# A change to a kernel

A Trainium2 kernel in raw Bass. Each change is traced through the code before it is run; then its result is given, and at the end why.

## The kernel

This version passes the check below.

~~~python
import concourse.bass as bass
from concourse import mybir
from contextlib import ExitStack
P = 128
def rectangles(n):
    room = -(-n * (n - 1) // 2 // P) * P
    for rows in range(n, 0, -1):
        found, j1, at = [], n, 0
        while j1 > 1:
            for r in range(min(rows, j1 - 1), 0, -1):
                rest = (j1 - r) * (j1 - r - 1) // 2
                left, step = j1 - r - 1, max(r - 1, 1)
                least = (left // step) * step * (step - 1) // 2
                if at + r * (j1 - 1) + rest + least <= room:
                    break
            found.append((j1 - r, j1, at))
            at += r * (j1 - 1)
            j1 -= r
        if at <= room:
            return found, room
    raise ValueError(n)
def dlrm_tower(nc, ids, dense, tables, w_dense, w_pairs, b1, w2, b2, w3, out):
    fp32, int32 = mybir.dt.float32, mybir.dt.int32
    ACT, ALU = mybir.ActivationFunctionType, mybir.AluOpType
    B, D = dense.shape
    F = len(tables)
    N = F + 1
    H1, H2 = w2.shape[1] * P, w2.shape[2]
    M1, M2 = H1 // P, H2 // P
    TILES = B // P
    SIDES = 2
    STEPS = TILES // SIDES
    SB = SIDES * P
    RECTANGLES, PLACES = rectangles(N)
    C = PLACES // P
    Q = 4
    GROUPS = [range(q, min(q + Q, N)) for q in range(0, N, Q)]
    NT = 3
    S = 32
    visits = [(side, q) for side in range(SIDES) for q in range(len(GROUPS))]
    per_bank = [len(range(k, len(visits), NT)) for k in range(NT)]
    def visit(side, q):
        n = side * len(GROUPS) + q
        return n % NT, n // NT
    def on_scalar(q):
        return q % 2 == 0
    ctx = ExitStack()
    with ctx:
        def sb(name, shape, dt=fp32):
            return ctx.enter_context(nc.sbuf_tensor(name, shape, dt))
        def pb(name):
            return ctx.enter_context(nc.psum_tensor(name, [P, 512], fp32))
        def sem(name):
            return ctx.enter_context(nc.semaphore(name))
        idx = [sb(f"idx{s}", [P, F], int32) for s in range(SIDES)]
        rows = [sb(f"rows{s}", [P, N, D]) for s in range(SIDES)]
        featT = [sb(f"featT{s}", [P, P * N + S]) for s in range(SIDES)]
        square = sb("square", [P, N - 1, S])
        pairs = sb("pairs", [P, PLACES])
        pairsT = sb("pairsT", [P, C, SB])
        denseT = sb("denseT", [P, SB])
        hid1 = sb("hid1", [P, M1, SB])
        hid2 = sb("hid2", [P, M2, SB])
        y_row = sb("y_row", [1, B])
        ident = sb("ident", [P, P])
        wd_parts = sb("wd_parts", [P, 2, H1])
        wd = sb("wd", [P, H1])
        wp = sb("wp", [P, C, H1])
        w2s = sb("w2s", [P, M1, H2])
        w3s = sb("w3s", [P, M2])
        b1s = sb("b1s", [P, M1])
        b2s = sb("b2s", [P, M2])
        bankT = [pb(f"bankT{k}") for k in range(NT)]
        gram = ctx.enter_context(nc.psum_tensor("gram", [P, S, S], fp32))
        bankZ = pb("bankZ")
        bankH = [pb(f"bankH{k}") for k in range(2)]
        idx_loaded = [sem(f"idx_loaded{s}") for s in range(SIDES)]
        gathers_begun = sem("gathers_begun")
        dense_loaded = [sem(f"dense_loaded{s}") for s in range(SIDES)]
        rows_loaded = [[sem(f"rows_loaded{s}_{q}") for q in range(len(GROUPS))] for s in range(SIDES)]
        rows_used = [sem(f"rows_used{s}") for s in range(SIDES)]
        bankT_full = [sem(f"bankT_full{k}") for k in range(NT)]
        bankT_free = [sem(f"bankT_free{k}") for k in range(NT)]
        ident_zero = sem("ident_zero")
        ident_ready = sem("ident_ready")
        slack_ready = sem("slack_ready")
        weights_loaded = sem("weights_loaded")
        dense_parts_loaded = sem("dense_parts_loaded")
        wd_ready = sem("wd_ready")
        gram_full = sem("gram_full")
        square_ready = sem("square_ready")
        pairs_ready = sem("pairs_ready")
        bankZ_full = sem("bankZ_full")
        pairsT_ready = sem("pairsT_ready")
        bankH_full = [sem(f"bankH_full{k}") for k in range(2)]
        hid1_ready = sem("hid1_ready")
        hid2_ready = sem("hid2_ready")
        y_taken = sem("y_taken")
        y_stored = sem("y_stored")
        ids_t = ids.rearrange("(t p) f -> t p f", p=P)
        dense_t = dense.rearrange("(t p) d -> t p d", p=P)
        block = ctx.enter_context(nc.Block())
        def by_sample(side):
            return featT[side][:, 0:P * N].rearrange("p (b n) -> p b n", n=N)
        @block.sync
        def _(sp):
            with sp.Fori(0, STEPS) as i:
                for side in range(SIDES):
                    sp.wait_ge(rows_used[side], i + 1)
                    t = i * SIDES + side
                    sp.dma_start(idx[side][:, :], ids_t[bass.ds(t, 1), :, :].rearrange("a p f -> p (a f)"))\
                      .then_inc(idx_loaded[side], 16)
                    sp.dma_start(rows[side][:, 0, :], dense_t[bass.ds(t, 1), :, :].rearrange("a p d -> p (a d)"))\
                      .then_inc(dense_loaded[side], 16)
            sp.wait_ge(y_taken, STEPS + 1)
            sp.dma_start(out.rearrange("b a -> a b"), y_row[:, :]).then_inc(y_stored, 16)
            sp.wait_ge(y_stored, 16)
        @block.gpsimd
        def _(pool):
            nc.gpsimd.memset(ident[:, :], 0.0).then_inc(ident_zero, 1)
            pool.wait_ge(ident_zero, 1)
            nc.gpsimd.affine_select(out=ident[:, :], in_=ident[:, :], compare_op=ALU.not_equal, fill=1.0,
                                    base=0, pattern=[[-1, P]], channel_multiplier=1).then_inc(ident_ready, 1)
            with pool.Fori(0, STEPS) as i:
                for side in range(SIDES):
                    pool.wait_ge(idx_loaded[side], i * 16 + 16)
                    nc.gpsimd.sem_inc(gathers_begun, 1)
                    for q, group in enumerate(GROUPS):
                        for slot in group:
                            if slot:
                                f = slot - 1
                                nc.gpsimd.indirect_dma_start(
                                    rows[side][:, slot, :], None, tables[f][:, :],
                                    bass.IndirectOffsetOnAxis(ap=idx[side][:, f:f + 1], axis=0),
                                ).then_inc(rows_loaded[side][q], 16)
        @block.tensor
        def _(pe):
            for side in range(SIDES):
                nc.tensor.sem_inc(rows_used[side], 1)
            pe.wait_ge(ident_ready, 1)
            pe.wait_ge(slack_ready, SIDES)
            pe.wait_ge(weights_loaded, 5 * 16)
            pe.wait_ge(wd_ready, 1)
            def transpose_group(i, side, q):
                k, before = visit(side, q)
                gathered = len([slot for slot in GROUPS[q] if slot])
                pe.wait_ge(rows_loaded[side][q], (i + 1) * (16 * gathered))
                if q == 0:
                    pe.wait_ge(dense_loaded[side], (i + 1) * 16)
                pe.wait_ge(bankT_free[k], i * per_bank[k] + before + 1)
                for n, slot in enumerate(GROUPS[q]):
                    last = nc.tensor.transpose(bankT[k][:, n * P:(n + 1) * P], rows[side][:, slot, :], ident[:, :])
                last.then_inc(bankT_full[k], 1)
            def products(i, side):
                for k in range(NT):
                    of_bank = [n for n, (s, _) in enumerate(visits) if s <= side and n % NT == k]
                    pe.wait_ge(bankT_free[k], i * per_bank[k] + len(of_bank) + 1)
                x = featT[side]
                for g in range(S):
                    for a in range(P // S):
                        at = (a * S + g) * N
                        last = nc.tensor.matmul(gram[a * S:(a + 1) * S, g, 0:N - 1], x[:, at:at + S],
                                                x[:, at + 1:at + N], start=True, stop=True)
                        if g == a == 0:
                            last.then_inc(rows_used[side], 1)
                last.then_inc(gram_full, 1)
            def transpose_pairs(i, side):
                pe.wait_ge(pairs_ready, i * SIDES + side + 1)
                if side:
                    pe.wait_ge(pairsT_ready, i * SIDES + side)
                for c in range(C):
                    last = nc.tensor.transpose(bankZ[:, c * P:(c + 1) * P], pairs[:, c * P:(c + 1) * P], ident[:, :])
                last.then_inc(bankZ_full, 1)
            def layer1(i, half):
                for m in (2 * half, 2 * half + 1):
                    o = bankH[half][:, (m % 2) * SB:(m % 2 + 1) * SB]
                    w = slice(m * P, (m + 1) * P)
                    nc.tensor.matmul(o, wd[:, w], denseT[:, :], start=True, stop=False)
                    for c in range(C):
                        last = nc.tensor.matmul(o, wp[:, c, w], pairsT[:, c, :], start=False, stop=c == C - 1)
                last.then_inc(bankH_full[half], 1)
            with pe.Fori(0, STEPS) as i:
                for q in range(len(GROUPS)):
                    transpose_group(i, 0, q)
                products(i, 0)
                transpose_group(i, 1, 0)
                transpose_group(i, 1, 1)
                transpose_pairs(i, 0)
                for q in range(2, len(GROUPS)):
                    transpose_group(i, 1, q)
                products(i, 1)
                transpose_pairs(i, 1)
                pe.wait_ge(pairsT_ready, i * SIDES + SIDES)
                layer1(i, 0)
                pe.wait_ge(y_taken, i + 1)
                layer1(i, 1)
                pe.wait_ge(hid1_ready, i * 2 + 2)
                for m in range(M2):
                    for c in range(M1):
                        last = nc.tensor.matmul(bankH[0][:, m * SB:(m + 1) * SB], w2s[:, c, m * P:(m + 1) * P],
                                                hid1[:, c, :], start=c == 0, stop=c == M1 - 1)
                last.then_inc(bankH_full[0], 1)
                pe.wait_ge(hid2_ready, i + 1)
                for c in range(M2):
                    last = nc.tensor.matmul(bankH[1][0:1, 0:SB], w3s[:, c:c + 1], hid2[:, c, :],
                                            start=c == 0, stop=c == M2 - 1)
                last.then_inc(bankH_full[1], 1)
        def copy_out(i, eng, copy, side, q):
            k, before = visit(side, q)
            eng.wait_ge(bankT_full[k], i * per_bank[k] + before + 1)
            group = GROUPS[q]
            src = bankT[k][:, 0:len(group) * P].rearrange("p (n b) -> p n b", b=P)
            dst = by_sample(side)[:, :, group[0]:group[-1] + 1].rearrange("p b n -> p n b")
            copy(dst, src).then_inc(bankT_free[k], 1)
        @block.scalar
        def _(act):
            nc.scalar.sem_inc(y_taken, 1)
            act.dma_start(wd_parts[:, :, :], w_dense).then_inc(dense_parts_loaded, 16)
            for dst, src in ((wp[:, :, :], w_pairs), (w2s[:, :, :], w2), (w3s[:, :], w3),
                             (b1s[:, :], b1), (b2s[:, :], b2)):
                act.dma_start(dst, src).then_inc(weights_loaded, 16)
            act.wait_ge(weights_loaded, 5 * 16)
            def pairs_out(i, side):
                act.wait_ge(bankZ_full, i * SIDES + side + 1)
                nc.scalar.copy(pairsT[:, :, side * P:(side + 1) * P],
                               bankZ[:, 0:C * P].rearrange("p (c b) -> p c b", b=P)).then_inc(pairsT_ready, 1)
            with act.Fori(0, STEPS) as i:
                for side in range(SIDES):
                    for q in range(len(GROUPS)):
                        if on_scalar(q):
                            if q == 0:
                                k, before = visit(side, q)
                                act.wait_ge(bankT_full[k], i * per_bank[k] + before + 1)
                                nc.scalar.copy(denseT[:, side * P:(side + 1) * P], bankT[k][:, 0:P])
                            copy_out(i, act, nc.scalar.copy, side, q)
                        if side == 1 and q == 1:
                            pairs_out(i, 0)
                pairs_out(i, 1)
                for half in range(2):
                    act.wait_ge(bankH_full[half], i * 2 + 1)
                    for m in (2 * half, 2 * half + 1):
                        last = nc.scalar.activation(hid1[:, m, :], bankH[half][:, (m % 2) * SB:(m % 2 + 1) * SB],
                                                    ACT.Relu, bias=b1s[:, m:m + 1])
                    last.then_inc(hid1_ready, 1)
                act.wait_ge(bankH_full[0], i * 2 + 2)
                for m in range(M2):
                    last = nc.scalar.activation(hid2[:, m, :], bankH[0][:, m * SB:(m + 1) * SB],
                                                ACT.Relu, bias=b2s[:, m:m + 1])
                last.then_inc(hid2_ready, 1)
                act.wait_ge(bankH_full[1], i * 2 + 2)
                nc.scalar.copy(y_row[:, bass.ds(i * SB, SB)], bankH[1][0:1, 0:SB]).then_inc(y_taken, 1)
        @block.vector
        def _(dve):
            for k in range(NT):
                nc.vector.sem_inc(bankT_free[k], 1)
            for side in range(SIDES):
                nc.vector.memset(featT[side][:, P * N:P * N + S], 0.0).then_inc(slack_ready, 1)
            dve.wait_ge(dense_parts_loaded, 16)
            nc.vector.tensor_tensor(wd[:, :], wd_parts[:, 0, :], wd_parts[:, 1, :], ALU.add).then_inc(wd_ready, 1)
            with dve.Fori(0, STEPS) as i:
                for side in range(SIDES):
                    for q in range(len(GROUPS)):
                        if not on_scalar(q):
                            copy_out(i, dve, nc.vector.tensor_copy, side, q)
                    dve.wait_ge(gram_full, i * SIDES + side + 1)
                    nc.vector.transpose(square[:, :, :], gram[:, :, 0:N - 1].rearrange("p g j -> p j g"))\
                      .then_inc(square_ready, 1)
                    dve.wait_ge(square_ready, i * SIDES + side + 1)
                    for j0, j1, at in RECTANGLES:
                        width = j1 - 1
                        last = nc.vector.tensor_copy(
                            pairs[:, at:at + (j1 - j0) * width].rearrange("p (j i) -> p j i", i=width),
                            square[:, j0 - 1:j1 - 1, 0:width])
                    last.then_inc(pairs_ready, 1)
_TABLES = [f"tbl_{f}" for f in range(26)]
def kernel(**inputs):
    import numpy as _np
    import concourse.bacc as _bacc
    from concourse import mybir as _mybir
    from concourse.bass_utils import run_bass_kernel_spmd as _run
    dense, ids = _np.asarray(inputs["r_dense_features"]), _np.asarray(inputs["ids"])
    w1, w2, w3 = (_np.asarray(inputs[n]) for n in ("W_top1", "W_top2", "W_top3"))
    d, n, h1, h2 = dense.shape[1], ids.shape[1] + 1, w1.shape[1], w2.shape[1]
    found, places = rectangles(n)
    w_pairs = _np.zeros((places, h1), w1.dtype)
    row = {}
    for i in range(n):
        for j in range(i + 1, n):
            row[i, j] = d + len(row)
    for j0, j1, at in found:
        for j in range(j0, j1):
            for i in range(j):
                w_pairs[at + (j - j0) * (j1 - 1) + i] = w1[row[i, j]]
    w_pairs = w_pairs.reshape(-1, P, h1).transpose(1, 0, 2)
    w_dense = _np.stack([w1[0:d], w1[d + len(row):]], axis=1)
    arrays = {
        "ids": ids, "dense": dense, **{t: _np.asarray(inputs[t]) for t in _TABLES},
        "w_dense": w_dense, "w_pairs": w_pairs,
        "b1": _np.asarray(inputs["b_top1"]).reshape(-1, P).T,
        "w2": w2.reshape(-1, P, h2).transpose(1, 0, 2),
        "b2": _np.asarray(inputs["b_top2"]).reshape(-1, P).T,
        "w3": w3.reshape(-1, P).T,
    }
    nc = _bacc.Bacc("TRN2", target_bir_lowering=False, num_devices=1)
    given = {k: _np.ascontiguousarray(a) for k, a in arrays.items()}
    ap = {k: nc.dram_tensor(f"in_{k}", a.shape, _mybir.dt.from_np(a.dtype), kind="ExternalInput").ap()
          for k, a in given.items()}
    out = nc.dram_tensor("out_y", (dense.shape[0], 1), _mybir.dt.float32, kind="ExternalOutput").ap()
    dlrm_tower(nc, ap["ids"], ap["dense"], [ap[t] for t in _TABLES], ap["w_dense"], ap["w_pairs"],
               ap["b1"], ap["w2"], ap["b2"], ap["w3"], out)
    r = _run(nc, [{f"in_{k}": a for k, a in given.items()}], core_ids=[0])
    return r.results[0]["out_y"]
~~~

## The check

Each version is built for the chip and then run in the instruction-level simulator with its race detector on. The run must end, and the outputs must be finite and agree with the reference within bounds. A version can fail by a data race, a semaphore race, a deadlock, NaN or inf, wrong values, a read of memory that it has not written, or a refusal by the build. The simulator fills memory that was never written with NaN and refuses most reads of bytes that still belong to an earlier tile.

## Change 1, to the kernel above

~~~diff
--- before.py
+++ after.py
@@ -19,12 +19,15 @@
         if at <= room:
             return found, room
     raise ValueError(n)
-def dlrm_tower(nc, ids, dense, tables, w_dense, w_pairs, b1, w2, b2, w3, out):
-    fp32, int32 = mybir.dt.float32, mybir.dt.int32
+def chunk_rows(n_rows):
+    return max(r for r in range(1, P + 1) if n_rows % r == 0)
+def dlrm_tower(nc, cold_ids, hot_ids, dense, cold, hot, w_dense, w_pairs, b1, w2, b2, w3, out):
+    fp32, fp32r, int32 = mybir.dt.float32, mybir.dt.float32r, mybir.dt.int32
     ACT, ALU = mybir.ActivationFunctionType, mybir.AluOpType
     B, D = dense.shape
-    F = len(tables)
-    N = F + 1
+    HOT = len(hot)
+    N = 1 + len(cold) + HOT
+    NC = 1 + len(cold)
     H1, H2 = w2.shape[1] * P, w2.shape[2]
     M1, M2 = H1 // P, H2 // P
     TILES = B // P
@@ -34,14 +37,27 @@
     RECTANGLES, PLACES = rectangles(N)
     C = PLACES // P
     Q = 4
-    GROUPS = [range(q, min(q + Q, N)) for q in range(0, N, Q)]
+    GROUPS = [range(q, min(q + Q, NC)) for q in range(0, NC, Q)]
+    S = 32
+    R = chunk_rows(hot[0].shape[0])
+    CH = [t.shape[0] // R for t in hot]
+    assert all(t.shape[0] % R == 0 for t in hot)
+    OH = 3
+    PER_VISIT = 512 // SB
+    LOTS = [range(h, min(h + PER_VISIT, HOT)) for h in range(0, HOT, PER_VISIT)]
     NT = 3
-    S = 32
-    visits = [(side, q) for side in range(SIDES) for q in range(len(GROUPS))]
-    per_bank = [len(range(k, len(visits), NT)) for k in range(NT)]
-    def visit(side, q):
-        n = side * len(GROUPS) + q
-        return n % NT, n // NT
+    VISITS = [("T", side, q) for side in range(SIDES) for q in range(len(GROUPS))] \
+        + [("hot", 0, m) for m in range(len(LOTS))]
+    per_step = [len(range(k, len(VISITS), NT)) for k in range(NT)]
+    before_loop = [0] * NT
+    for n in range(len(VISITS) - len(LOTS), len(VISITS)):
+        before_loop[n % NT] += 1
+    def visit(i, what, side, q):
+        n = VISITS.index((what, side, q))
+        return n % NT, i * per_step[n % NT] + (before_loop[n % NT] + n // NT)
+    def filled(i, side, q):
+        n = VISITS.index(("T", side, q))
+        return n % NT, i * len(range(n % NT, SIDES * len(GROUPS), NT)) + (n // NT + 1)
     def on_scalar(q):
         return q % 2 == 0
     ctx = ExitStack()
@@ -52,20 +68,27 @@
             return ctx.enter_context(nc.psum_tensor(name, [P, 512], fp32))
         def sem(name):
             return ctx.enter_context(nc.semaphore(name))
-        idx = [sb(f"idx{s}", [P, F], int32) for s in range(SIDES)]
-        rows = [sb(f"rows{s}", [P, N, D]) for s in range(SIDES)]
+        idx = [sb(f"idx{s}", [P, NC - 1], int32) for s in range(SIDES)]
+        rows = [sb(f"rows{s}", [P, NC, D]) for s in range(SIDES)]
         featT = [sb(f"featT{s}", [P, P * N + S]) for s in range(SIDES)]
         square = sb("square", [P, N - 1, S])
         pairs = sb("pairs", [P, PLACES])
-        pairsT = sb("pairsT", [P, C, SB])
-        denseT = sb("denseT", [P, SB])
+        pairsT = [sb(f"pairsT_{x}", [P, C, SB], fp32r) for x in ("high", "low")]
+        denseT = [sb(f"denseT_{x}", [P, SB], fp32r) for x in ("high", "low")]
         hid1 = sb("hid1", [P, M1, SB])
         hid2 = sb("hid2", [P, M2, SB])
         y_row = sb("y_row", [1, B])
         ident = sb("ident", [P, P])
-        wd_parts = sb("wd_parts", [P, 2, H1])
-        wd = sb("wd", [P, H1])
-        wp = sb("wp", [P, C, H1])
+        row_no_int = sb("row_no_int", [P, max(CH)], int32)
+        row_no = sb("row_no", [P, max(CH)])
+        ids_wide = sb("ids_wide", [P, HOT, SB], int32)
+        onehot = [sb(f"onehot{o}", [P, max(CH), SB], fp32r) for o in range(OH)]
+        table = [[sb(f"table{h}_{x}", [P, CH[h], D], fp32r) for x in ("high", "low")] for h in range(HOT)]
+        wd = [sb(f"wd_{x}", [P, H1], fp32r) for x in ("high", "low")]
+        wp = [sb(f"wp_{x}", [P, C, H1], fp32r) for x in ("high", "low")]
+        STAGE = max(2 * H1, max(CH) * D)
+        stage = [sb(f"stage{s}", [P, STAGE]) for s in range(2)]
+        wd_sum = sb("wd_sum", [P, H1])
         w2s = sb("w2s", [P, M1, H2])
         w3s = sb("w3s", [P, M2])
         b1s = sb("b1s", [P, M1])
@@ -83,41 +106,79 @@
         bankT_free = [sem(f"bankT_free{k}") for k in range(NT)]
         ident_zero = sem("ident_zero")
         ident_ready = sem("ident_ready")
+        row_no_counted = sem("row_no_counted")
+        row_no_ready = sem("row_no_ready")
         slack_ready = sem("slack_ready")
-        weights_loaded = sem("weights_loaded")
-        dense_parts_loaded = sem("dense_parts_loaded")
-        wd_ready = sem("wd_ready")
+        small_loaded = sem("small_loaded")
+        staged = [sem(f"staged{s}") for s in range(2)]
+        wd_summed = sem("wd_summed")
+        high_ready = sem("high_ready")
+        split_ready = sem("split_ready")
+        ids_wide_loaded = sem("ids_wide_loaded")
+        onehot_ready = sem("onehot_ready")
+        onehot_used = sem("onehot_used")
         gram_full = sem("gram_full")
         square_ready = sem("square_ready")
         pairs_ready = sem("pairs_ready")
         bankZ_full = sem("bankZ_full")
+        pairsT_high_ready = sem("pairsT_high_ready")
         pairsT_ready = sem("pairsT_ready")
+        denseT_ready = sem("denseT_ready")
         bankH_full = [sem(f"bankH_full{k}") for k in range(2)]
         hid1_ready = sem("hid1_ready")
         hid2_ready = sem("hid2_ready")
         y_taken = sem("y_taken")
         y_stored = sem("y_stored")
-        ids_t = ids.rearrange("(t p) f -> t p f", p=P)
+        ids_t = cold_ids.rearrange("(t p) f -> t p f", p=P)
         dense_t = dense.rearrange("(t p) d -> t p d", p=P)
+        def staged_view(n, parts, width):
+            return stage[n % 2][0:parts, 0:width]
+        SPLITS = []
+        for h in range(HOT):
+            SPLITS.append((hot[h].rearrange("(c p) d -> p c d", p=R),
+                           staged_view(len(SPLITS), R, CH[h] * D).rearrange("p (c d) -> p c d", d=D),
+                           [table[h][x][0:R, :, :] for x in range(2)]))
+        TABLES_SPLIT = len(SPLITS)
+        for c in range(0, C, 2):
+            m = min(2, C - c)
+            SPLITS.append((w_pairs[:, c:c + m, :],
+                           staged_view(len(SPLITS), P, m * H1).rearrange("p (c h) -> p c h", h=H1),
+                           [wp[x][:, c:c + m, :] for x in range(2)]))
+        DENSE_STAGE = len(SPLITS)
+        dense_parts = stage[DENSE_STAGE % 2][:, 0:2 * H1].rearrange("p (a h) -> p a h", a=2)
         block = ctx.enter_context(nc.Block())
         def by_sample(side):
             return featT[side][:, 0:P * N].rearrange("p (b n) -> p b n", n=N)
+        def wait(eng, semaphore, value):
+            if not isinstance(value, int) or value > 0:
+                eng.wait_ge(semaphore, value)
         @block.sync
         def _(sp):
-            with sp.Fori(0, STEPS) as i:
+            def load_tile(i, side):
+                t = i * SIDES + side
+                sp.dma_start(idx[side][:, :], ids_t[bass.ds(t, 1), :, :].rearrange("a p f -> p (a f)"))\
+                  .then_inc(idx_loaded[side], 16)
+                sp.dma_start(rows[side][:, 0, :], dense_t[bass.ds(t, 1), :, :].rearrange("a p d -> p (a d)"))\
+                  .then_inc(dense_loaded[side], 16)
+            def load_ids_wide(i):
+                sp.dma_start(ids_wide[:, :, :], hot_ids[:, bass.ds(i * SB, SB)].partition_broadcast(P))\
+                  .then_inc(ids_wide_loaded, 16)
+            load_tile(0, 0)
+            load_tile(0, 1)
+            load_ids_wide(0)
+            with sp.Fori(0, STEPS - 1) as i:
+                sp.wait_ge(onehot_ready, (i + 1) * HOT)
+                load_ids_wide(i + 1)
                 for side in range(SIDES):
                     sp.wait_ge(rows_used[side], i + 1)
-                    t = i * SIDES + side
-                    sp.dma_start(idx[side][:, :], ids_t[bass.ds(t, 1), :, :].rearrange("a p f -> p (a f)"))\
-                      .then_inc(idx_loaded[side], 16)
-                    sp.dma_start(rows[side][:, 0, :], dense_t[bass.ds(t, 1), :, :].rearrange("a p d -> p (a d)"))\
-                      .then_inc(dense_loaded[side], 16)
+                    load_tile(i + 1, side)
             sp.wait_ge(y_taken, STEPS + 1)
             sp.dma_start(out.rearrange("b a -> a b"), y_row[:, :]).then_inc(y_stored, 16)
             sp.wait_ge(y_stored, 16)
         @block.gpsimd
         def _(pool):
             nc.gpsimd.memset(ident[:, :], 0.0).then_inc(ident_zero, 1)
+            nc.gpsimd.iota(row_no_int[:, :], [[R, max(CH)]], base=0, channel_multiplier=1).then_inc(row_no_counted, 1)
             pool.wait_ge(ident_zero, 1)
             nc.gpsimd.affine_select(out=ident[:, :], in_=ident[:, :], compare_op=ALU.not_equal, fill=1.0,
                                     base=0, pattern=[[-1, P]], channel_multiplier=1).then_inc(ident_ready, 1)
@@ -130,31 +191,37 @@
                             if slot:
                                 f = slot - 1
                                 nc.gpsimd.indirect_dma_start(
-                                    rows[side][:, slot, :], None, tables[f][:, :],
+                                    rows[side][:, slot, :], None, cold[f][:, :],
                                     bass.IndirectOffsetOnAxis(ap=idx[side][:, f:f + 1], axis=0),
                                 ).then_inc(rows_loaded[side][q], 16)
         @block.tensor
         def _(pe):
-            for side in range(SIDES):
-                nc.tensor.sem_inc(rows_used[side], 1)
-            pe.wait_ge(ident_ready, 1)
-            pe.wait_ge(slack_ready, SIDES)
-            pe.wait_ge(weights_loaded, 5 * 16)
-            pe.wait_ge(wd_ready, 1)
+            def hot_rows(i, m):
+                k, before = visit(i, "hot", 0, m)
+                wait(pe, bankT_free[k], before)
+                for h in LOTS[m]:
+                    pe.wait_ge(onehot_ready, (i + 1) * HOT + (h + 1))
+                    o = bankT[k][:, (h - LOTS[m][0]) * SB:(h - LOTS[m][0] + 1) * SB]
+                    hot1 = onehot[h % OH]
+                    for c in range(CH[h]):
+                        for x in range(2):
+                            last = nc.tensor.matmul(o, table[h][x][0:R, c, :], hot1[0:R, c, :],
+                                                    start=c == x == 0, stop=c == CH[h] - 1 and x == 1)
+                    last.then_inc(onehot_used, 1)
             def transpose_group(i, side, q):
-                k, before = visit(side, q)
+                k, before = visit(i, "T", side, q)
                 gathered = len([slot for slot in GROUPS[q] if slot])
-                pe.wait_ge(rows_loaded[side][q], (i + 1) * (16 * gathered))
+                pe.wait_ge(rows_loaded[side][q], i * (16 * gathered) + 16 * gathered)
                 if q == 0:
-                    pe.wait_ge(dense_loaded[side], (i + 1) * 16)
-                pe.wait_ge(bankT_free[k], i * per_bank[k] + before + 1)
+                    pe.wait_ge(dense_loaded[side], i * 16 + 16)
+                wait(pe, bankT_free[k], before)
                 for n, slot in enumerate(GROUPS[q]):
                     last = nc.tensor.transpose(bankT[k][:, n * P:(n + 1) * P], rows[side][:, slot, :], ident[:, :])
                 last.then_inc(bankT_full[k], 1)
             def products(i, side):
+                upto = VISITS.index(("T", side, len(GROUPS) - 1))
                 for k in range(NT):
-                    of_bank = [n for n, (s, _) in enumerate(visits) if s <= side and n % NT == k]
-                    pe.wait_ge(bankT_free[k], i * per_bank[k] + len(of_bank) + 1)
+                    pe.wait_ge(bankT_free[k], i * per_step[k] + (before_loop[k] + len(range(k, upto + 1, NT))))
                 x = featT[side]
                 for g in range(S):
                     for a in range(P // S):
@@ -165,7 +232,7 @@
                             last.then_inc(rows_used[side], 1)
                 last.then_inc(gram_full, 1)
             def transpose_pairs(i, side):
-                pe.wait_ge(pairs_ready, i * SIDES + side + 1)
+                pe.wait_ge(pairs_ready, i * SIDES + (side + 1))
                 if side:
                     pe.wait_ge(pairsT_ready, i * SIDES + side)
                 for c in range(C):
@@ -175,11 +242,31 @@
                 for m in (2 * half, 2 * half + 1):
                     o = bankH[half][:, (m % 2) * SB:(m % 2 + 1) * SB]
                     w = slice(m * P, (m + 1) * P)
-                    nc.tensor.matmul(o, wd[:, w], denseT[:, :], start=True, stop=False)
-                    for c in range(C):
-                        last = nc.tensor.matmul(o, wp[:, c, w], pairsT[:, c, :], start=False, stop=c == C - 1)
+                    blocks = [([wd[x][:, w] for x in range(2)], [denseT[x][:, :] for x in range(2)])]
+                    blocks += [([wp[x][:, c, w] for x in range(2)], [pairsT[x][:, c, :] for x in range(2)])
+                               for c in range(C)]
+                    for n, (weight, value) in enumerate(blocks):
+                        nc.tensor.matmul(o, weight[0], value[0], start=n == 0, stop=False)
+                        nc.tensor.matmul(o, weight[0], value[1], start=False, stop=False)
+                        last = nc.tensor.matmul(o, weight[1], value[0], start=False, stop=n == C)
                 last.then_inc(bankH_full[half], 1)
-            with pe.Fori(0, STEPS) as i:
+            def layer2(i):
+                pe.wait_ge(hid1_ready, i * 2 + 2)
+                for m in range(M2):
+                    for c in range(M1):
+                        last = nc.tensor.matmul(bankH[0][:, m * SB:(m + 1) * SB], w2s[:, c, m * P:(m + 1) * P],
+                                                hid1[:, c, :], start=c == 0, stop=c == M1 - 1)
+                last.then_inc(bankH_full[0], 1)
+            def layer3(i):
+                pe.wait_ge(hid2_ready, i + 1)
+                for c in range(M2):
+                    last = nc.tensor.matmul(bankH[1][0:1, 0:SB], w3s[:, c:c + 1], hid2[:, c, :],
+                                            start=c == 0, stop=c == M2 - 1)
+                last.then_inc(bankH_full[1], 1)
+            def step(i, with_hot):
+                def fill(m):
+                    if with_hot and m < len(LOTS):
+                        hot_rows(i, m)
                 for q in range(len(GROUPS)):
                     transpose_group(i, 0, q)
                 products(i, 0)
@@ -189,98 +276,185 @@
                 for q in range(2, len(GROUPS)):
                     transpose_group(i, 1, q)
                 products(i, 1)
+                fill(0)
                 transpose_pairs(i, 1)
+                fill(1)
+                pe.wait_ge(denseT_ready, i * SIDES + SIDES)
                 pe.wait_ge(pairsT_ready, i * SIDES + SIDES)
                 layer1(i, 0)
                 pe.wait_ge(y_taken, i + 1)
                 layer1(i, 1)
-                pe.wait_ge(hid1_ready, i * 2 + 2)
-                for m in range(M2):
-                    for c in range(M1):
-                        last = nc.tensor.matmul(bankH[0][:, m * SB:(m + 1) * SB], w2s[:, c, m * P:(m + 1) * P],
-                                                hid1[:, c, :], start=c == 0, stop=c == M1 - 1)
-                last.then_inc(bankH_full[0], 1)
-                pe.wait_ge(hid2_ready, i + 1)
-                for c in range(M2):
-                    last = nc.tensor.matmul(bankH[1][0:1, 0:SB], w3s[:, c:c + 1], hid2[:, c, :],
-                                            start=c == 0, stop=c == M2 - 1)
-                last.then_inc(bankH_full[1], 1)
-        def copy_out(i, eng, copy, side, q):
-            k, before = visit(side, q)
-            eng.wait_ge(bankT_full[k], i * per_bank[k] + before + 1)
+                fill(2)
+                layer2(i)
+                for m in range(3, len(LOTS)):
+                    fill(m)
+                layer3(i)
+            for side in range(SIDES):
+                pe.wait_ge(slack_ready, side + 1)
+            pe.wait_ge(split_ready, TABLES_SPLIT)
+            for m in range(len(LOTS)):
+                hot_rows(-1, m)
+            pe.wait_ge(ident_ready, 1)
+            pe.wait_ge(split_ready, len(SPLITS) + 1)
+            pe.wait_ge(small_loaded, 4 * 16)
+            with pe.Fori(0, STEPS - 1) as i:
+                step(i, True)
+            step(STEPS - 1, False)
+        def copy_group(i, eng, copy, side, q):
+            k, count = filled(i, side, q)
+            eng.wait_ge(bankT_full[k], count)
             group = GROUPS[q]
             src = bankT[k][:, 0:len(group) * P].rearrange("p (n b) -> p n b", b=P)
+            if q == 0:
+                copy(denseT[0][:, side * P:(side + 1) * P], src[:, 0, :])
             dst = by_sample(side)[:, :, group[0]:group[-1] + 1].rearrange("p b n -> p n b")
             copy(dst, src).then_inc(bankT_free[k], 1)
         @block.scalar
         def _(act):
             nc.scalar.sem_inc(y_taken, 1)
-            act.dma_start(wd_parts[:, :, :], w_dense).then_inc(dense_parts_loaded, 16)
-            for dst, src in ((wp[:, :, :], w_pairs), (w2s[:, :, :], w2), (w3s[:, :], w3),
-                             (b1s[:, :], b1), (b2s[:, :], b2)):
-                act.dma_start(dst, src).then_inc(weights_loaded, 16)
-            act.wait_ge(weights_loaded, 5 * 16)
-            def pairs_out(i, side):
-                act.wait_ge(bankZ_full, i * SIDES + side + 1)
-                nc.scalar.copy(pairsT[:, :, side * P:(side + 1) * P],
-                               bankZ[:, 0:C * P].rearrange("p (c b) -> p c b", b=P)).then_inc(pairsT_ready, 1)
-            with act.Fori(0, STEPS) as i:
+            for dst, src in ((w2s[:, :, :], w2), (w3s[:, :], w3), (b1s[:, :], b1), (b2s[:, :], b2)):
+                act.dma_start(dst, src).then_inc(small_loaded, 16)
+            for n in range(DENSE_STAGE + 1):
+                wait(act, split_ready, n - 1)
+                view, src = (SPLITS[n][1], SPLITS[n][0]) if n < DENSE_STAGE else (dense_parts, w_dense)
+                act.dma_start(view, src).then_inc(staged[n % 2], 16)
+            def copy_hot(i, m):
+                k, _ = visit(i, "hot", 0, m)
+                act.wait_ge(onehot_used, (i + 1) * HOT + (LOTS[m][-1] + 1))
+                lot, first = LOTS[m], NC + LOTS[m][0]
+                src = bankT[k][:, 0:len(lot) * SB].rearrange("p (n s b) -> p n s b", s=SIDES, b=P)
+                for side in range(SIDES):
+                    last = nc.scalar.copy(by_sample(side)[:, :, first:first + len(lot)].rearrange("p b n -> p n b"),
+                                          src[:, :, side, :])
+                last.then_inc(bankT_free[k], 1)
+            def pairs_high(i, side):
+                act.wait_ge(bankZ_full, i * SIDES + (side + 1))
+                nc.scalar.copy(pairsT[0][:, :, side * P:(side + 1) * P],
+                               bankZ[:, 0:C * P].rearrange("p (c b) -> p c b", b=P)).then_inc(pairsT_high_ready, 1)
+            def hidden1(i, half):
+                act.wait_ge(bankH_full[half], i * 2 + 1)
+                for m in (2 * half, 2 * half + 1):
+                    last = nc.scalar.activation(hid1[:, m, :], bankH[half][:, (m % 2) * SB:(m % 2 + 1) * SB],
+                                                ACT.Relu, bias=b1s[:, m:m + 1])
+                last.then_inc(hid1_ready, 1)
+            def step(i, with_hot):
+                def fill(m):
+                    if with_hot and m < len(LOTS):
+                        copy_hot(i, m)
                 for side in range(SIDES):
                     for q in range(len(GROUPS)):
                         if on_scalar(q):
-                            if q == 0:
-                                k, before = visit(side, q)
-                                act.wait_ge(bankT_full[k], i * per_bank[k] + before + 1)
-                                nc.scalar.copy(denseT[:, side * P:(side + 1) * P], bankT[k][:, 0:P])
-                            copy_out(i, act, nc.scalar.copy, side, q)
+                            copy_group(i, act, nc.scalar.copy, side, q)
                         if side == 1 and q == 1:
-                            pairs_out(i, 0)
-                pairs_out(i, 1)
-                for half in range(2):
-                    act.wait_ge(bankH_full[half], i * 2 + 1)
-                    for m in (2 * half, 2 * half + 1):
-                        last = nc.scalar.activation(hid1[:, m, :], bankH[half][:, (m % 2) * SB:(m % 2 + 1) * SB],
-                                                    ACT.Relu, bias=b1s[:, m:m + 1])
-                    last.then_inc(hid1_ready, 1)
+                            pairs_high(i, 0)
+                fill(0)
+                pairs_high(i, 1)
+                fill(1)
+                hidden1(i, 0)
+                hidden1(i, 1)
+                fill(2)
                 act.wait_ge(bankH_full[0], i * 2 + 2)
                 for m in range(M2):
                     last = nc.scalar.activation(hid2[:, m, :], bankH[0][:, m * SB:(m + 1) * SB],
                                                 ACT.Relu, bias=b2s[:, m:m + 1])
                 last.then_inc(hid2_ready, 1)
+                for m in range(3, len(LOTS)):
+                    fill(m)
                 act.wait_ge(bankH_full[1], i * 2 + 2)
                 nc.scalar.copy(y_row[:, bass.ds(i * SB, SB)], bankH[1][0:1, 0:SB]).then_inc(y_taken, 1)
+            for m in range(len(LOTS)):
+                copy_hot(-1, m)
+            act.wait_ge(small_loaded, 4 * 16)
+            with act.Fori(0, STEPS - 1) as i:
+                step(i, True)
+            step(STEPS - 1, False)
         @block.vector
         def _(dve):
-            for k in range(NT):
-                nc.vector.sem_inc(bankT_free[k], 1)
+            def split(n, source, parts):
+                nc.vector.tensor_copy(parts[0], source).then_inc(high_ready, 1)
+                dve.wait_ge(high_ready, n + 1)
+                return nc.vector.tensor_tensor(parts[1], source, parts[0].bitcast(fp32), ALU.subtract)
+            def onehots(i, h):
+                if h == 0:
+                    dve.wait_ge(ids_wide_loaded, i * 16 + 32)
+                wait(dve, onehot_used, (i + 1) * HOT + (h - OH + 1))
+                for c in range(CH[h]):
+                    last = nc.vector.tensor_scalar(onehot[h % OH][0:R, c, :], ids_wide[0:R, h, :],
+                                                   row_no[0:R, c:c + 1], None, ALU.is_equal)
+                last.then_inc(onehot_ready, 1)
+            def dense_low(i, side):
+                k, before = visit(i, "T", side, 0)
+                dve.wait_ge(bankT_free[k], before + 1)
+                mine = slice(side * P, (side + 1) * P)
+                nc.vector.tensor_tensor(denseT[1][:, mine], by_sample(side)[:, :, 0],
+                                        denseT[0][:, mine].bitcast(fp32), ALU.subtract).then_inc(denseT_ready, 1)
+            def triangle(i, side):
+                dve.wait_ge(gram_full, i * SIDES + (side + 1))
+                nc.vector.transpose(square[:, :, :], gram[:, :, 0:N - 1].rearrange("p g j -> p j g"))\
+                  .then_inc(square_ready, 1)
+                dve.wait_ge(square_ready, i * SIDES + (side + 1))
+                for j0, j1, at in RECTANGLES:
+                    width = j1 - 1
+                    last = nc.vector.tensor_copy(
+                        pairs[:, at:at + (j1 - j0) * width].rearrange("p (j i) -> p j i", i=width),
+                        square[:, j0 - 1:j1 - 1, 0:width])
+                last.then_inc(pairs_ready, 1)
+            def pairs_low(i, side):
+                dve.wait_ge(pairsT_high_ready, i * SIDES + (side + 1))
+                mine = slice(side * P, (side + 1) * P)
+                nc.vector.tensor_tensor(pairsT[1][:, :, mine], bankZ[:, 0:C * P].rearrange("p (c b) -> p c b", b=P),
+                                        pairsT[0][:, :, mine].bitcast(fp32), ALU.subtract).then_inc(pairsT_ready, 1)
+            def step(i, with_hot):
+                def make(h):
+                    if with_hot and h < HOT:
+                        onehots(i, h)
+                for side in range(SIDES):
+                    dense_low(i, side)
+                    for q in range(len(GROUPS)):
+                        if not on_scalar(q):
+                            copy_group(i, dve, nc.vector.tensor_copy, side, q)
+                        if side == 1 and q == 1:
+                            pairs_low(i, 0)
+                    if side == 1:
+                        for h in range(OH):
+                            make(h)
+                    triangle(i, side)
+                make(OH)
+                pairs_low(i, 1)
+                for h in range(OH + 1, HOT):
+                    make(h)
             for side in range(SIDES):
                 nc.vector.memset(featT[side][:, P * N:P * N + S], 0.0).then_inc(slack_ready, 1)
-            dve.wait_ge(dense_parts_loaded, 16)
-            nc.vector.tensor_tensor(wd[:, :], wd_parts[:, 0, :], wd_parts[:, 1, :], ALU.add).then_inc(wd_ready, 1)
-            with dve.Fori(0, STEPS) as i:
-                for side in range(SIDES):
-                    for q in range(len(GROUPS)):
-                        if not on_scalar(q):
-                            copy_out(i, dve, nc.vector.tensor_copy, side, q)
-                    dve.wait_ge(gram_full, i * SIDES + side + 1)
-                    nc.vector.transpose(square[:, :, :], gram[:, :, 0:N - 1].rearrange("p g j -> p j g"))\
-                      .then_inc(square_ready, 1)
-                    dve.wait_ge(square_ready, i * SIDES + side + 1)
-                    for j0, j1, at in RECTANGLES:
-                        width = j1 - 1
-                        last = nc.vector.tensor_copy(
-                            pairs[:, at:at + (j1 - j0) * width].rearrange("p (j i) -> p j i", i=width),
-                            square[:, j0 - 1:j1 - 1, 0:width])
-                    last.then_inc(pairs_ready, 1)
-_TABLES = [f"tbl_{f}" for f in range(26)]
+            dve.wait_ge(row_no_counted, 1)
+            nc.vector.tensor_copy(row_no[:, :], row_no_int[:, :]).then_inc(row_no_ready, 1)
+            for n, (_, view, parts) in enumerate(SPLITS):
+                dve.wait_ge(staged[n % 2], (n // 2 + 1) * 16)
+                split(n, view, parts).then_inc(split_ready, 1)
+            dve.wait_ge(staged[DENSE_STAGE % 2], (DENSE_STAGE // 2 + 1) * 16)
+            nc.vector.tensor_tensor(wd_sum[:, :], dense_parts[:, 0, :], dense_parts[:, 1, :], ALU.add)\
+              .then_inc(wd_summed, 1)
+            dve.wait_ge(wd_summed, 1)
+            split(DENSE_STAGE, wd_sum[:, :], [wd[x][:, :] for x in range(2)]).then_inc(split_ready, 1)
+            dve.wait_ge(row_no_ready, 1)
+            for h in range(HOT):
+                onehots(-1, h)
+            with dve.Fori(0, STEPS - 1) as i:
+                step(i, True)
+            step(STEPS - 1, False)
+N_TABLES = 26
+N_HOT = 7
 def kernel(**inputs):
     import numpy as _np
     import concourse.bacc as _bacc
     from concourse import mybir as _mybir
     from concourse.bass_utils import run_bass_kernel_spmd as _run
     dense, ids = _np.asarray(inputs["r_dense_features"]), _np.asarray(inputs["ids"])
+    tables = [_np.asarray(inputs[f"tbl_{f}"]) for f in range(N_TABLES)]
     w1, w2, w3 = (_np.asarray(inputs[n]) for n in ("W_top1", "W_top2", "W_top3"))
-    d, n, h1, h2 = dense.shape[1], ids.shape[1] + 1, w1.shape[1], w2.shape[1]
+    d, n, h1, h2 = dense.shape[1], N_TABLES + 1, w1.shape[1], w2.shape[1]
+    by_size = sorted(range(N_TABLES), key=lambda f: len(tables[f]))
+    hot, cold = sorted(by_size[:N_HOT]), sorted(by_size[N_HOT:])
+    feature = [0] + [1 + f for f in cold + hot]
     found, places = rectangles(n)
     w_pairs = _np.zeros((places, h1), w1.dtype)
     row = {}
@@ -290,11 +464,13 @@
     for j0, j1, at in found:
         for j in range(j0, j1):
             for i in range(j):
-                w_pairs[at + (j - j0) * (j1 - 1) + i] = w1[row[i, j]]
+                pair = tuple(sorted((feature[i], feature[j])))
+                w_pairs[at + (j - j0) * (j1 - 1) + i] = w1[row[pair]]
     w_pairs = w_pairs.reshape(-1, P, h1).transpose(1, 0, 2)
     w_dense = _np.stack([w1[0:d], w1[d + len(row):]], axis=1)
     arrays = {
-        "ids": ids, "dense": dense, **{t: _np.asarray(inputs[t]) for t in _TABLES},
+        "cold_ids": ids[:, cold], "hot_ids": ids[:, hot].T, "dense": dense,
+        **{f"tbl_{f}": tables[f] for f in range(N_TABLES)},
         "w_dense": w_dense, "w_pairs": w_pairs,
         "b1": _np.asarray(inputs["b_top1"]).reshape(-1, P).T,
         "w2": w2.reshape(-1, P, h2).transpose(1, 0, 2),
@@ -306,7 +482,8 @@
     ap = {k: nc.dram_tensor(f"in_{k}", a.shape, _mybir.dt.from_np(a.dtype), kind="ExternalInput").ap()
           for k, a in given.items()}
     out = nc.dram_tensor("out_y", (dense.shape[0], 1), _mybir.dt.float32, kind="ExternalOutput").ap()
-    dlrm_tower(nc, ap["ids"], ap["dense"], [ap[t] for t in _TABLES], ap["w_dense"], ap["w_pairs"],
+    dlrm_tower(nc, ap["cold_ids"], ap["hot_ids"], ap["dense"], [ap[f"tbl_{f}"] for f in cold],
+               [ap[f"tbl_{f}"] for f in hot], ap["w_dense"], ap["w_pairs"],
                ap["b1"], ap["w2"], ap["b2"], ap["w3"], out)
     r = _run(nc, [{f"in_{k}": a for k, a in given.items()}], core_ids=[0])
     return r.results[0]["out_y"]
~~~

### Trace

1. Hunks in order.
- Helpers: `chunk_rows`, new signature, `fp32r`, `NC`, `HOT`, `R`, `CH`, `LOTS`, `VISITS`, `visit`, `filled`.
- Buffers: `rows`/`idx` shrink to the cold slots. High/low fp32r pairs appear for `pairsT`, `denseT`, `wd`, `wp`, `table`. Also new are `onehot`, `ids_wide`, `row_no`, `stage`, `wd_sum`.
- Semaphores: `staged`, `split_ready`, `high_ready`, `onehot_ready/used`, `denseT_ready`, `pairsT_high_ready` and others.
- Sync: step 0 is loaded before the loop, and the loop prefetches i+1.
- Pool: an iota. Tensor: `hot_rows`, three-term layer 1, last step peeled.
- Scalar: staging DMAs, `copy_hot`, `pairs_high`. Vector: splits, one-hots, low parts.
- Host: tables sorted into hot and cold, pair rows permuted.

2. Constants. N=27, cold 19, NC=20, five groups of four, HOT=7. SB=256 gives `PER_VISIT`=2 and lots {0,1},{2,3},{4,5},{6}. `VISITS` has 10 T entries and 4 hot. `per_step`=[5,5,4]. The hot n are 10..13 on banks 1,2,0,1, so `before_loop`=[1,2,1].

3. Do the bank counts agree? Prologue i=-1: n=10 gives -5+2+3=0, n=11 -4+1+3=0, n=12 -5+1+4=0, n=13 -5+2+4=1. The first three skip the wait, and lot 3 waits for the copy of lot 0. Step 0: n=0 waits 1 on bank 0 (lot 2 copied), n=1 waits 2, n=2 waits 1. At n=10, i=0, 2+3=5: two prologue frees plus n=1,4,7. In the last step the T counts use the same formula with i=STEPS-1. `filled` counts only T fills, 4/3/3 per step, matching `bankT_full`, which hot fills never increment. The counts close.

4. Can different increments meet one `bankT_free` wait? Scalar and Vector both increment it, but each fill of a bank waits for the preceding free, so the increments of one bank form a chain. `dense_low` waits `before + 1`, the free of exactly its q=0 visit. `products(i,0)` on bank 0 waits 5i+1+2, which includes all earlier hot copies. Closed.

5. Is a one-hot slot overwritten early? The wait is `(i + 1) * HOT + (h - OH + 1)`. Within a step, h=3 needs count 1, so h=0 is used. Across steps, h=0 uses slot 0, last occupied by h=6, whose use makes the count 7(i+1). The wait asks only 7(i+1)-2, two short. Does something else order it? `make(0)` in step i follows `dense_low(i, 1)`, which waits for Scalar's copy of a step-i transpose. That transpose stands on Tensor after `hot_rows(i-1, 3)`, and the Trainium skill states that matmuls complete in program order. Hence h=6 of the prior batch has been read. The short count is covered by that chain; for i=0 the prior batch is the prologue.

6. `ids_wide`: `load_ids_wide(i + 1)` waits `onehot_ready` at 7(i+1), all reads of the old ids. `onehots(-1,0)` waits 16, and i=0 waits 32. Only one such DMA is in flight, so each 16 belongs to one transfer.

7. Removed initial increments of `rows_used`: step 0 loads need none, since nothing uses the buffers yet. In the loop `rows_used` ≥ i+1 comes from the first product matmul of step i, after its transposes. Those waited for the gathers and dense load, so idx, rows and both DMA semaphores are settled. The final trip loads STEPS-1.

8. Staging. DMA n waits `split_ready` ≥ n-1, meaning split n-2 on the same stage half is done. Seven tables, C=3 gives two pair splits, so `DENSE_STAGE`=9 on half 1 with wait (9//2+1)*16=80, the fifth transfer on that half. Tensor waits 7 before the tables and 10 before layer 1. The low subtraction reads the high part on the same Vector engine; `high_ready` n+1 separates them, and `wd_summed` separates the sum.

9. Does hot data overwrite `featT` while it is read? `hot_rows` stands after `products(i, 1)` on Tensor, and `copy_hot` waits for its completion. Both sides' reads are over. `dense_low` reads column 0, which hot copies do not touch. `copy_hot` waits the lot's last `onehot_used`, so both halves of the bank are complete. The two 256-column groups run one after the other, so clearing bits at the second start leaves the first sum's data.

10. `denseT`, `pairsT`: `denseT[0]` is copied by Scalar before the feature copy that increments `bankT_free`; the Trainium skill calls the ScalarE queue strict FIFO. The next overwrite follows the y copy of the step, hence after layer 3 and layer 1. `bankZ` is read by Scalar, then by Vector after `pairsT_high_ready`. Side 1's transpose waits `pairsT_ready`, and the next step's follows layer 1's wait for both. No bank collision is left.

11. Deadlock? One middle step: Tensor fill(0) needs h=0,1, made before `triangle(i,1)`. fill(1) needs h=3, made right after the triangle, waiting only for h=0's use. Vector `pairs_low(i,1)` needs `pairs_high`, which Scalar runs after `copy_hot` lot 0. h=4,5,6 need uses of h=1,2,3, all issued by then. fill(2) precedes layer 2, while Scalar does both hidden halves before its fill(2). Lot 3 stands before layer 3 on Tensor and after `hid2` on Scalar. No cycle. In the prologue, staging precedes `copy_hot` and waits only on Vector splits.

12. Operands and values. Both matmul operands are fp32r, each written as fp32r by Scalar or Vector; `bankZ` is the sole PSUM input of its subtraction. The one-hot compares ids with c*R+p, matching `(c p) d`; both are exact in fp32. High and low table parts restore the row; layer 1 keeps three cross terms. Pair weights are looked up by sorted original feature, and the products are symmetric. Only rows 0:R and chunks below CH[h] are read, all written.

13. Space and the assert: hot table sizes are not printed, so the sum cannot be formed. With H1=512 the fixed buffers come to roughly 100 KiB; each chunk adds about 3 KiB of one-hots, 1 KiB per table and up to 1 KiB of stage. Whether every hot size divides by R depends on unseen sizes.

14. Weighing: no fault followed from the printed lines. The riskiest new access is the slot-0 one-hot write across steps, closed by `dve.wait_ge(bankT_free[k], before + 1)` in `dense_low`. What remains is capacity or the divisibility assert. The forecast is a pass.

Verdict before the run: it passes the check (chance of passing: 80 in 100).

### Result

The version passed the check.

## Why change 1 passed

A near version failed with a data race:

~~~text
RaceCondition: Single-core race (core 0)
WRITE(idx0) without proper synchronization with prior op READ(idx0) that updates rows_loaded0_0 to 16, but this WRITE only waited on rows_loaded0_0 >= 0. The current op is SDMA packets on HWDGE queue of SP (qSPDynamicHW) engines 0,1,2,3,4,5,6,7,8,9,10,11,12,13,14,15 (#6 on engine 0).
Prior Instruction I-132 :  PL DMACopy out=[dt.float32@rows0_set+128:[[2560, 128], [1, 128]]] in=[dt.float32@in_tbl_0_set:[[128, 125000], [1, 128]], dt.int32@idx0_set:[[19, 128], [1, 1]], R[Pool_last_index_130]] queue=qPoolDynamic mode=Copy oob_is_err=True cce_op=AluOpType.bypass single_packet=False ant_dge_precooked=False  update:S[rows_loaded0_0]+=16
[cut]
~~~

From that version to this one (the hunks that bear on the fault; 9 others are left out):

~~~diff
--- before.py
+++ after.py
@@ -427,5 +425,4 @@
                     make(h)
             for side in range(SIDES):
-                nc.vector.sem_inc(rows_used[side], 1)
                 nc.vector.memset(featT[side][:, P * N:P * N + S], 0.0).then_inc(slack_ready, 1)
             dve.wait_ge(row_no_counted, 1)
~~~

The easiest place to break was the prefetch into `idx` and `rows`. In the original kernel, `nc.tensor.sem_inc(rows_used[side], 1)` gave the credit for the step 0 load inside the loop. Now step 0 is loaded ahead of the loop by `load_tile(0, 0)` and `load_tile(0, 1)`. Trip i still does `sp.wait_ge(rows_used[side], i + 1)` but then runs `load_tile(i + 1, side)`. That is right only if `rows_used` starts at 0. Count 1 then comes from the first product matmul of step 0, issued after side 0's transposes. `transpose_group` for group 0 waits `rows_loaded0_0` at 48, so its three gathers have finished reading `idx0`.

The near version kept a credit on Vector: `nc.vector.sem_inc(rows_used[side], 1)`. On trip 0 that met the wait at once. The load for step 1, `load_tile(1, 0)`, could overwrite `idx0` while the first gather, the one that updates `rows_loaded0_0` to 16, was reading it. The message names this pair and says the write waited only for `rows_loaded0_0 >= 0`. Dropping that line removes the cause.

The deciding rule comes from the code and the message: a wait orders a write only after the increments that satisfy it and the work ordered before those increments. The nine other differing hunks are not printed here.

On a chip. No chip run of this version is shown, and a pass in the simulator leaves that open.

The trace in hindsight. The forecast was right. Step 7 decided it: it counted `rows_used` without an initial credit and tied `i + 1` to the first product matmul, behind the gather waits. Step 5 found the slot 0 wait two short, 7(i+1)-2 against 7(i+1), and closed it through `dense_low` and the Scalar copy; the race detector reported nothing there. Step 13 rested on left-out shapes: hot table sizes, the divisibility assert and the full space sum. The result settles those for the build and for the inputs used.

To carry over. When a loop's first load is moved ahead of it and the loop then prefetches the next tile, recount the "buffer free" semaphore from zero and remove any initial credit, so that each wait is met only by the last reader of the tile being replaced.
